# A change to a kernel

A Trainium2 kernel in Tile for eight cores. Each change is traced through the code before it is run; then its result is given, and at the end why.

## The inputs

From the reference program:

~~~python
kernel_name = 'mk_macaron_d2_jaxref_r8_83d8ac'
~~~

The reference program's inputs, by name, type and shape, before any split over the cores:

~~~text
L0_attn_x: bfloat16 [16, 512, 128]
L0_attn_Wq: bfloat16 [128, 128]
L0_attn_bq: bfloat16 [128]
L0_attn_Wk: bfloat16 [128, 128]
L0_attn_bk: bfloat16 [128]
L0_attn_Wv: bfloat16 [128, 128]
L0_attn_bv: bfloat16 [128]
L0_attn_Wo: bfloat16 [128, 128]
L0_attn_bo: bfloat16 [128]
L0_ffn_router_w: bfloat16 [128, 8]
L0_ffn_w1: bfloat16 [8, 128, 256]
L0_ffn_w3: bfloat16 [8, 128, 256]
L0_ffn_w2: bfloat16 [8, 256, 128]
L1_attn_ln_w: bfloat16 [128]
L1_attn_ln_b: bfloat16 [128]
L1_attn_W_qkv: bfloat16 [128, 384]
L1_attn_b_qkv: bfloat16 [384]
L1_attn_W_proj: bfloat16 [128, 128]
L1_attn_b_proj: bfloat16 [128]
L1_ffn_Wg: bfloat16 [128, 8]
L1_ffn_bg: bfloat16 [8]
L1_ffn_W1: bfloat16 [8, 128, 512]
L1_ffn_b1: bfloat16 [8, 512]
L1_ffn_W2: bfloat16 [8, 512, 128]
L1_ffn_b2: bfloat16 [8, 128]
~~~

## The kernel

This version passes the check below.

~~~python
import concourse.bass as bass
import concourse.tile as tile
from concourse import mybir
BF = mybir.dt.bfloat16
HF = mybir.dt.float16
F32 = mybir.dt.float32
AF = mybir.ActivationFunctionType
OP = mybir.AluOpType
AX = mybir.AxisListType
P = 128
NB = 2
NT = 4
T = 512
E = 8
EPS = 1e-5
SCALE = 1.0 / (8.0 ** 0.5)
SHIFT1 = 30.0
def input_shard_spec():
    return {"L0_attn_x": (("core_a", "core_b", "hbm"), None, None)}
class Pipeline:
    def __init__(self):
        self.now = 0
        self.items = []
        self.bg = []
    def at(self, delay, fn):
        self.items.append((self.now + delay, delay, len(self.items), fn))
    def tick(self, steps=1):
        due = sorted((i for i in self.items if i[0] <= self.now), key=lambda i: i[:3])
        self.items = [i for i in self.items if i[0] > self.now]
        for i in due:
            i[3]()
        for _ in range(steps):
            self.step()
        self.now += 1
    def step(self):
        while self.bg:
            ready, gen = self.bg[0]
            if not ready():
                return
            if next(gen, self) is not self:
                return
            self.bg.pop(0)
    def drain_bg(self):
        while self.bg:
            if not self.bg[0][0]():
                self.tick(0)
            self.step()
    def flush(self):
        while self.items:
            self.tick(0)
def kernel(tc, ins, outs):
    nc = tc.nc
    V, S, G, PE, SY = nc.vector, nc.scalar, nc.gpsimd, nc.tensor, nc.sync
    ET = mybir.EngineType
    from contextlib import ExitStack
    ctx = ExitStack()
    with ctx:
        cp = ctx.enter_context(tc.sbuf_pool(name="consts", bufs=1))
        wk = ctx.enter_context(tc.sbuf_pool(name="work", bufs=3))
        sm = ctx.enter_context(tc.sbuf_pool(name="small", bufs=4))
        pp = ctx.enter_context(tc.sbuf_pool(name="probs", bufs=4))
        pmm = ctx.enter_context(tc.psum_pool(name="mm", bufs=1))
        py = ctx.enter_context(tc.psum_pool(name="y", bufs=2))
        pm = ctx.enter_context(tc.psum_pool(name="misc", bufs=2))
        xb = cp.tile([P, NB * NT, P], BF, name="xb")
        rw = cp.tile([P, E], BF, name="rw")
        w1 = cp.tile([P, E, 256], BF, name="w1")
        w3 = cp.tile([P, E, 256], BF, name="w3")
        w2 = cp.tile([P, E, 2, P], BF, name="w2")
        def ldx(b):
            SY.dma_start(out=xb[:, b * NT:(b + 1) * NT, :],
                         in_=ins["L0_attn_x"][b].rearrange("(p t) h -> p t h", t=NT))
        ldx(0)
        SY.dma_start(out=rw[:], in_=ins["L0_ffn_router_w"][:, :])
        for (a, z) in ((0, 2), (2, 8)):
            SY.dma_start(out=w1[:, a:z], in_=ins["L0_ffn_w1"][a:z].rearrange("e h f -> h e f"))
            SY.dma_start(out=w3[:, a:z], in_=ins["L0_ffn_w3"][a:z].rearrange("e h f -> h e f"))
            SY.dma_start(out=w2[:, a:z], in_=ins["L0_ffn_w2"][a:z].rearrange("e (f c) h -> f e c h", f=P))
            if a == 0:
                ldx(1)
        wraw = cp.tile([P, 4, P], BF, name="wraw")
        bcols = cp.tile([P, 6], BF, name="bcols")
        wqkv1 = cp.tile([P, 3 * P], BF, name="wqkv1")
        wproj1 = cp.tile([P, P], BF, name="wproj1")
        bob = cp.tile([P, 2, P], BF, name="bob")
        b2 = cp.tile([E, P], BF, name="b2")
        wgx = cp.tile([P, E], BF, name="wgx")
        wgb = cp.tile([P, E], BF, name="wgb")
        W1x = cp.tile([P, E, 512], BF, name="W1x")
        W1b = cp.tile([P, E, 512], BF, name="W1b")
        W2 = cp.tile([P, E, 4, P], BF, name="W2")
        for i, n in enumerate(("Wq", "Wk", "Wv", "Wo")):
            SY.dma_start(out=wraw[:, i, :], in_=ins["L0_attn_" + n][:, :])
        colsrc = [ins["L0_attn_bq"], ins["L0_attn_bv"],
                  ins["L1_attn_b_qkv"][0:128], ins["L1_attn_b_qkv"][256:384],
                  ins["L1_attn_ln_w"], ins["L1_attn_ln_b"]]
        with nc.allow_non_contiguous_dma(reason="bias columns"):
            for i, s_ in enumerate(colsrc):
                SY.dma_start(out=bcols[:, i:i + 1], in_=s_.rearrange("(p o) -> p o", o=1))
        SY.dma_start(out=bob[:, 0, :], in_=ins["L0_attn_bo"][:].partition_broadcast(P))
        SY.dma_start(out=bob[:, 1, :], in_=ins["L1_attn_b_proj"][:].partition_broadcast(P))
        SY.dma_start(out=wqkv1[:], in_=ins["L1_attn_W_qkv"][:, :])
        SY.dma_start(out=wproj1[:], in_=ins["L1_attn_W_proj"][:, :])
        S.preload_act_table_set("silu_and_others")
        mhalf = cp.tile([P, 8], F32, name="mhalf")
        G.memset(mhalf[:], -0.5)
        ident = cp.tile([P, P], BF, name="ident")
        G.memset(ident[:], 0.0)
        G.affine_select(out=ident[:], in_=ident[:], compare_op=OP.not_equal, fill=1.0, base=0,
                        pattern=[[-1, P]], channel_multiplier=1)
        identh = cp.tile([P, P], HF, name="identh")
        sel = cp.tile([E, E, P], BF, name="sel")
        V.memset(sel[:], 0.0)
        V.tensor_copy(identh[:], ident[:])
        onesz = cp.tile([P, 160], HF, name="onesz")
        vzb = [cp.tile([P, NT * 4, 160], HF, name="vzb%d" % i) for i in range(NB)]
        wgh = cp.tile([P, E], HF, name="wgh")
        W1 = cp.tile([P, E, 512], HF, name="W1")
        cnt = [0]
        def bank():
            i = cnt[0]
            cnt[0] += 1
            return pmm.tile([P, T], F32, name="mb%d" % (i % 4), tag="mb%d" % (i % 4), offset=2048 * (i % 4))[:]
        def pair():
            cnt[0] += cnt[0] % 2
            i = cnt[0]
            cnt[0] += 2
            i = i // 2 % 2
            return pmm.tile([P, 2, T], F32, name="mp%d" % i, tag="mp%d" % i, offset=4096 * i)
        def mm1(out, lhsT, rhs, start=True, stop=True, **kw):
            PE.matmul(out, lhsT, rhs, start=start, stop=stop, **kw)
        pl = Pipeline()
        def stats(src, res):
            st = sm.tile([P, NT, 6], F32, name="st")
            mv = sm.tile([P, NT, 2], F32, name="mv")
            ve = sm.tile([P, NT], F32, name="ve")
            rstd = sm.tile([P, NT], F32, name="rstd")
            for t in range(NT):
                V.bn_stats(st[:, t, :], src[:, t, :])
                V.bn_aggr(mv[:, t, :], st[:, t, :])
                if t == 1:
                    yield
            V.tensor_scalar(ve[:], mv[:, :, 1], EPS, None, OP.add)
            G.tensor_tensor(rstd[:], ve[:], mhalf[:, 0:NT], OP.pow)
            yield
            res += [mv, rstd]
        def normT(src, mv, rs, res, natural=False, const=False, act=False):
            xn = wk.tile([P, NT, P], HF, name="xn")
            tp = pm.tile([P, NT, P], HF, name="tp", tag="misc")
            xT = wk.tile([P, T], HF, name="xT", bufs=4)
            for t in range(NT):
                V.tensor_scalar(xn[:, t, :], src[:, t, :], mv[:, t, 0:1], rs[:, t:t + 1], OP.subtract, OP.mult)
            if const:
                V.memset(xn[:, :, P - 1:P], 1.0)
            yield
            for t in range(NT):
                PE.transpose(tp[:, t, :], xn[:, t, :], identh[:])
            yield
            o, i = (xT[:].rearrange("h (p t) -> h t p", t=NT), tp[:]) if natural else \
                (xT[:], tp[:].rearrange("p t q -> p (t q)"))
            if act:
                S.activation(o, i, AF.Copy)
            else:
                V.tensor_copy(o, i)
            yield
            res.append(xT)
        def route(xT, wr, eps, res):
            lp = pm.tile([P, NT, E], F32, name="lp", tag="misc")
            for t in range(NT):
                mm1(lp[:, t, :], xT[:, t * P:(t + 1) * P], wr[:])
            yield
            l = sm.tile([P, NT, E], F32, name="l")
            V.tensor_copy(l[:], lp[:])
            m8 = sm.tile([P, NT, E], F32, name="m8")
            for t in range(NT):
                V.max(m8[:, t, :], l[:, t, :])
            d = sm.tile([P, NT, E], F32, name="d")
            V.tensor_tensor(d[:], l[:], m8[:, :, 0:1].to_broadcast([P, NT, E]), OP.subtract)
            th = sm.tile([P, NT, E], F32, name="th")
            msk = sm.tile([P, NT, E], F32, name="msk")
            V.tensor_tensor(msk[:], l[:], m8[:, :, 1:2].to_broadcast([P, NT, E]), OP.is_ge)
            yield
            S.activation(th[:], d[:], AF.Tanh, scale=0.5)
            yield
            den = sm.tile([P, NT, E], F32, name="den")
            V.tensor_scalar(den[:], th[:], -1.0, 1.0, OP.mult, OP.add)
            V.reciprocal(den[:], den[:])
            ex = sm.tile([P, NT, E], F32, name="ex")
            V.scalar_tensor_tensor(ex[:], th[:], 1.0, den[:], OP.add, OP.mult)
            em = sm.tile([P, NT, E], F32, name="em")
            V.tensor_tensor(em[:], ex[:], msk[:], OP.mult)
            s2 = sm.tile([P, NT], F32, name="s2")
            V.tensor_reduce(s2[:], em[:], AX.X, OP.add)
            if eps:
                s8 = sm.tile([P, NT], F32, name="s8")
                V.tensor_reduce(s8[:], ex[:], AX.X, OP.add)
                V.scalar_tensor_tensor(s2[:], s8[:], eps, s2[:], OP.mult, OP.add)
            r2 = sm.tile([P, NT], F32, name="r2")
            V.reciprocal(r2[:], s2[:])
            comb = sm.tile([P, NT, E], F32, name="comb")
            V.scalar_tensor_tensor(comb[:], em[:], 0.5, r2[:].unsqueeze(2).to_broadcast([P, NT, E]), OP.mult, OP.mult)
            cb = sm.tile([P, NT, E], HF, name="cb")
            V.tensor_copy(cb[:], comb[:])
            yield
            ctp = pm.tile([E, NT, P], HF, name="ctp", tag="misc")
            for t in range(NT):
                PE.transpose(ctp[:, t, :], cb[:, t, :], identh[:])
            yield
            cT = sm.tile([E, T], HF, name="cT")
            V.tensor_copy(cT[:], ctp[:].rearrange("p t q -> p (t q)"))
            yield
            res += [comb, cT]
        def gate(xT, cT, e, direct):
            bc = pm.tile([P, T], F32, name="bc", tag="misc")
            mm1(bc[:], sel[:, e, :], cT[:])
            xw = wk.tile([P, T], HF, name="xw", bufs=5)
            if direct:
                V.tensor_tensor(xw[:], bc[:], xT[:], OP.mult)
            else:
                cbc = wk.tile([P, T], HF, name="cbc")
                S.activation(cbc[:], bc[:], AF.Copy)
                G.tensor_tensor(xw[:], cbc[:], xT[:], OP.mult)
            return xw
        def ffn0_pre(xin, res, act=False):
            r = []
            yield from stats(xin, r)
            yield from normT(xin, r[0], r[1], r, act=act)
            xT = r[2]
            yield from route(xT, rw, 0.0, r)
            res += [xT, r[4], {e: gate(xT, r[4], e, True) for e in range(2)}]
            yield
        def ffn0(xin, xout, pre, done):
            xT, cT, xw = pre
            y = py.tile([P, NT, P], F32, name="y", tag="y")
            for e in range(E):
                for fc in range(2):
                    g = bank()
                    mm1(g, w1[:, e].rearrange("h (f c) -> h c f", c=2)[:, fc, :], xT[:])
                    sg = wk.tile([P, T], HF, name="sg", bufs=4)
                    S.activation(sg[:], g, AF.Silu)
                    if fc == 0 and e + 2 < E:
                        xw[e + 2] = gate(xT, cT, e + 2, False)
                    def up(e=e, fc=fc, sg=sg):
                        u = bank()
                        mm1(u, w3[:, e].rearrange("h (f c) -> h c f", c=2)[:, fc, :], xw[e][:])
                        h = wk.tile([P, T], HF, name="h", bufs=5)
                        V.tensor_tensor(h[:], u, sg[:], OP.mult)
                        def down():
                            for t in range(NT):
                                mm1(y[:, t, :], h[:, t * P:(t + 1) * P], w2[:, e, fc, :],
                                    start=(e == 0 and fc == 0 and t == 0), stop=(e == E - 1 and fc == 1),
                                    skip_group_check=True)
                            if e == E - 1 and fc == 1:
                                V.tensor_tensor(xout[:], y[:], xin[:], OP.add)
                                done()
                        pl.at(2, down)
                    pl.at(1, up)
                    yield
        def ffn1_pre(x, res):
            r = []
            yield from stats(x, r)
            yield from normT(x, r[0], r[1], r, const=True)
            yield from route(r[2], wgh, 1e-8, r)
            yb = pm.tile([P, NT, P], F32, name="yb", tag="misc")
            for t in range(NT):
                mm1(yb[:, t, :], r[4][:, t * P:(t + 1) * P], b2[:])
            yield
            V.tensor_tensor(x[:], yb[:], x[:], OP.add)
            res += [r[2], r[3]]
        def ffn1(x, pre, done, out_bf=None):
            xT, comb = pre
            for e in range(E):
                ys = []
                for fh in range(2):
                    g = pair()
                    for c in range(2):
                        mm1(g[:, c, :], W1[:, e].rearrange("h (f c) -> h c f", c=4)[:, fh * 2 + c, :], xT[:])
                    h = wk.tile([P, 2, T], HF, name="h1", bufs=4)
                    S.activation(h[:], g[:], AF.Gelu_apprx_tanh)
                    def down(e=e, fh=fh, h=h, ys=ys):
                        if fh == 0:
                            ys.append(py.tile([P, NT, P], F32, name="y1", tag="y"))
                        y = ys[0]
                        for t in range(NT):
                            for c in range(2):
                                mm1(y[:, t, :], h[:, c, t * P:(t + 1) * P], W2[:, e, fh * 2 + c, :],
                                    start=fh == 0 and t == 0 and c == 0, stop=fh == 1 and c == 1,
                                    skip_group_check=True)
                        if fh == 1:
                            dst = x if (out_bf is None or e < E - 1) else out_bf
                            for t in range(NT):
                                V.scalar_tensor_tensor(dst[:, t, :], y[:, t, :], comb[:, t, e:e + 1], x[:, t, :],
                                                       OP.mult, OP.add)
                            if e == E - 1:
                                done()
                    pl.at(2, down)
                    yield
        def qkv(zT, wq, wk_, wv, L, b, res):
            QT = wk.tile([P, 4, T], HF, name="QT", bufs=2)
            KT = wk.tile([P, T], HF, name="KT", bufs=2)
            qa = wk.tile([P, T], HF, name="qa", bufs=2)
            p = pm.tile([P, T], F32, name="qp", tag="misc")
            mm1(p[:], wq[:], zT[:])
            yield
            V.tensor_scalar(qa[:], p[:], bt[:, 2 * L:2 * L + 1], None, OP.add)
            p = pm.tile([P, T], F32, name="kp", tag="misc")
            mm1(p[:], wk_[:], zT[:])
            for s in range(4):
                V.tensor_scalar(QT[:, s, :], qa[:], ms[:, s:s + 1], None, OP.mult)
            yield
            V.tensor_copy(KT[:], p[:])
            vp = pm.tile([P, NT, P], F32, name="vp", tag="misc")
            for t in range(NT):
                mm1(vp[:, t, :], zT[:, t * P:(t + 1) * P], wv)
            yield
            Vz = vzb[b]
            V.tensor_copy(Vz[:].rearrange("p t (s w) -> p (t s) w", w=40)[:, :, 0:8],
                          vp[:].rearrange("p t (h d) -> p (t h) d", d=8))
            res += [QT, KT, Vz]
        def av(acc, lhs, s, kt, rhs, cols, first, last):
            for j in range(4):
                mm1(acc[32 * j:32 * j + 32, cols], lhs(kt * 4 + j, s), rhs(j), start=first, stop=last,
                    skip_group_check=True)
        def ones_l(kj, s):
            return onesz[:, 32 * s:32 * s + 32]
        def proj(O, Z, wo, x, done, natural=False):
            r = wk.tile([P, T], F32, name="r", bufs=2)
            V.reciprocal(r[:], Z[:])
            oT = wk.tile([P, T], HF, name="oT", bufs=2)
            V.tensor_tensor(oT[:], O[:], r[:], OP.mult)
            def fin():
                y = pm.tile([P, NT, P], F32, name="yo", tag="misc")
                for t in range(NT):
                    l = oT[:].rearrange("c (p t) -> c t p", t=NT)[:, t, :] if natural else oT[:, t * P:(t + 1) * P]
                    mm1(y[:, t, :], l, wo)
                V.tensor_tensor(x[:], y[:], x[:], OP.add)
                done()
            pl.at(2, fin)
        def attn0_pre(x, b, res, act=False):
            r = []
            yield from stats(x, r)
            yield from normT(x, r[0], r[1], r, natural=True, act=act)
            G.tensor_tensor(x[:], x[:], bout[:, 0:1, :].to_broadcast([P, NT, P]), OP.add)
            yield from qkv(r[2], wq0, wk0, wv0[:], 0, b, res)
        def attn0(x, pre, done):
            QT, KT, Vz = pre
            O = py.tile([P, T], F32, name="O", tag="y")
            Z = py.tile([P, T], F32, name="Z", tag="y")
            for s in range(4):
                for kp in range(2):
                    Pb = pp.tile([P, 4, 2, 160], BF, name="p0", tag="p0")
                    ws = (160, 160 if kp == 0 else 128)
                    for jj in range(2):
                        g = pair()
                        for kk in range(2):
                            kt = kp * 2 + kk
                            for c in range(2):
                                r = slice(64 * jj + 32 * c, 64 * jj + 32 * c + 32)
                                mm1(g[:, c, kk * 160:kk * 160 + ws[kk]], KT[r, kt * P:(kt + 1) * P],
                                    QT[r, s, kt * P:kt * P + ws[kk]])
                        w_ = sum(ws)
                        S.activation(Pb[:, 2 * jj:2 * jj + 2].rearrange("p j k q -> p j (k q)")[:, :, 0:w_],
                                     g[:, :, 0:w_], AF.Exp, scale=SCALE)
                        if jj == 1:
                            if kp == 0:
                                m4 = mask[:].unsqueeze(1).unsqueeze(1).to_broadcast([P, 4, 2, 160])
                                V.tensor_tensor(Pb[:], Pb[:], m4, OP.mult)
                            else:
                                for kk in range(2):
                                    d = Pb[:, :, kk, 0:ws[kk]]
                                    V.tensor_tensor(d, d, mask[:, 0:ws[kk]].unsqueeze(1).to_broadcast([P, 4, ws[kk]]),
                                                    OP.mult)
                            def unit(s=s, kp=kp, Pb=Pb, ws=ws):
                                for acc, lhs in ((O, lambda kj, s: Vz[:, kj, 32 * s:32 * s + 32]), (Z, ones_l)):
                                    for kk in range(2):
                                        kt = kp * 2 + kk
                                        av(acc, lhs, s, kt, lambda j: Pb[:, j, kk, 0:ws[kk]],
                                           slice(kt * P, kt * P + ws[kk]), s == 0 and kt == 0, s == 3 and kt == 3)
                                if s == 3 and kp == 1:
                                    proj(O, Z, wo0[:], x, done, natural=True)
                            pl.at(3, unit)
                        yield
        def attn1_pre(x, b, res):
            r = []
            yield from stats(x, r)
            mv, rs = r
            vz = sm.tile([P, NT], F32, name="vz")
            V.tensor_tensor(vz[:], rs[:], rs[:], OP.mult)
            V.tensor_tensor(vz[:], vz[:], mv[:, :, 1], OP.mult)
            V.tensor_scalar(vz[:], vz[:], EPS, None, OP.add)
            rs2 = sm.tile([P, NT], F32, name="rs2")
            G.tensor_tensor(rs2[:], vz[:], mhalf[:, 0:NT], OP.pow)
            yield
            yield
            r12 = sm.tile([P, NT], F32, name="r12")
            V.tensor_tensor(r12[:], rs2[:], rs[:], OP.mult)
            yield from normT(x, mv, r12, r)
            for t in range(NT):
                z = wk.tile([P, P], F32, name="z")
                V.tensor_scalar(z[:], x[:, t, :], mv[:, t, 0:1], rs[:, t:t + 1], OP.subtract, OP.mult)
                G.tensor_tensor(z[:], z[:], bout[:, 1, :], OP.add)
                G.tensor_tensor(x[:, t, :], x[:, t, :], z[:], OP.add)
            yield from qkv(r[2], wq1, wk1, wv1[:], 1, b, res)
        def attn1(x, pre, done):
            QT, KT, Vz = pre
            O = py.tile([P, T], F32, name="O", tag="y")
            Z = py.tile([P, T], F32, name="Z", tag="y")
            for s in range(4):
                for kt in range(NT):
                    Pb = pp.tile([P, 4, T], BF, name="p1", tag="p1")
                    for jj in range(2):
                        g = pair()
                        for c in range(2):
                            r = slice(64 * jj + 32 * c, 64 * jj + 32 * c + 32)
                            mm1(g[:, c, :], KT[r, kt * P:(kt + 1) * P], QT[r, s, :])
                        S.activation(Pb[:, 2 * jj:2 * jj + 2, :], g[:], AF.Exp, bias=-SHIFT1, scale=SCALE)
                        if jj == 1:
                            def unit(s=s, kt=kt, Pb=Pb):
                                for acc, lhs in ((O, lambda kj, s: Vz[:, kj, 32 * s:32 * s + 32]), (Z, ones_l)):
                                    av(acc, lhs, s, kt, lambda j: Pb[:, j, :], slice(0, T),
                                       s == 0 and kt == 0, s == 3 and kt == NT - 1)
                                if s == 3 and kt == NT - 1:
                                    proj(O, Z, wproj1[:], x, done)
                            pl.at(2, unit)
                        yield
        wq0 = cp.tile([P, P], BF, name="wq0")
        wk0 = cp.tile([P, P], BF, name="wk0")
        wq1 = cp.tile([P, P], HF, name="wq1")
        wk1 = cp.tile([P, P], HF, name="wk1")
        wv0 = cp.tile([P, P], BF, name="wv0")
        wo0 = cp.tile([P, P], BF, name="wo0")
        wv1 = cp.tile([P, P], HF, name="wv1")
        bc32 = cp.tile([P, 6], F32, name="bc32")
        bt = cp.tile([P, 4], F32, name="bt")
        btb = cp.tile([P, 4], BF, name="btb")
        bout = cp.tile([P, 2, P], F32, name="bout")
        ms = cp.tile([P, 4], F32, name="ms")
        mask = cp.tile([P, 160], BF, name="mask")
        def load_late():
            SY.dma_start(out=wgx[0:P - 1, :], in_=ins["L1_ffn_Wg"][0:P - 1, :])
            SY.dma_start(out=wgx[P - 1:P, :], in_=ins["L1_ffn_bg"][:].rearrange("(o e) -> o e", o=1))
            SY.dma_start(out=wgb[0:P - 1, :], in_=ins["L1_ffn_Wg"][P - 1, :].partition_broadcast(P - 1))
            SY.dma_start(out=b2[:], in_=ins["L1_ffn_b2"][:, :])
            SY.dma_start(out=W1x[0:P - 1], in_=ins["L1_ffn_W1"][:, 0:P - 1, :].rearrange("e h f -> h e f"))
            SY.dma_start(out=W1x[P - 1:P], in_=ins["L1_ffn_b1"][:, :].rearrange("(o e) f -> o e f", o=1))
            SY.dma_start(out=W1b[0:P - 1], in_=ins["L1_ffn_W1"][:, P - 1, :].partition_broadcast(P - 1))
            SY.dma_start(out=W2[:], in_=ins["L1_ffn_W2"][:].rearrange("e (f c) h -> f e c h", f=P))
        def prep():
            G.memset(mask[:], 1.0)
            G.affine_select(out=mask[:], in_=mask[:], compare_op=OP.is_ge, fill=0.0, base=0,
                            pattern=[[1, 160]], channel_multiplier=-1)
            G.affine_select(out=mask[:], in_=mask[:], compare_op=OP.is_ge, fill=0.0, base=31,
                            pattern=[[-1, 160]], channel_multiplier=1)
            V.tensor_reduce(ms[:], ident[:].rearrange("p (j s d) -> p s j d", s=4, d=8), AX.XY, OP.add)
            tpw = pm.tile([P, 4, P], BF, name="tpw", tag="misc")
            for i in range(4):
                PE.transpose(tpw[:, i, :], wraw[:, i, :], ident[:])
            yield
            for i, dst in ((0, wq0), (1, wk0), (2, wv0), (3, wo0)):
                S.activation(dst[:], tpw[:, i, :], AF.Copy)
            V.tensor_copy(bc32[:], bcols[:])
            lb = pm.tile([P, 2], F32, name="lb", tag="misc")
            for i in range(2):
                mm1(lb[:, i:i + 1], wqkv1[:, 2 * i * P:(2 * i + 1) * P], bcols[:, 5:6])
            yield
            V.tensor_tensor(bt[:, 2:4], lb[:], bc32[:, 2:4], OP.add)
            V.tensor_copy(bt[:, 0:2], bc32[:, 0:2])
            V.tensor_copy(btb[:], bt[:])
            for i, dst in ((0, wq1), (1, wk1), (2, wv1)):
                V.tensor_scalar(dst[:], wqkv1[:, i * P:(i + 1) * P], bc32[:, 4:5], None, OP.mult)
            yield
            po = pm.tile([P, 2, P], F32, name="po", tag="misc")
            mm1(po[:, 0, :], btb[:, 1:2].to_broadcast([P, P]), wo0[:])
            mm1(po[:, 1, :], btb[:, 3:4].to_broadcast([P, P]), wproj1[:])
            yield
            V.tensor_tensor(bout[:], po[:], bob[:], OP.add)
            G.memset(wgb[96:P, :], 0.0)
            G.memset(W1b[96:P], 0.0)
            G.memset(onesz[:], 0.0)
            G.memset(onesz[:].rearrange("p (s w) -> p s w", w=40)[:, :, 0:8], 1.0)
            for t_ in vzb:
                G.memset(t_[:], 0.0)
            load_late()
            yield
        def prep_late():
            G.tensor_tensor(wgh[:], wgx[:], wgb[:], OP.subtract)
            yield
            for e in range(E):
                G.tensor_tensor(W1[:, e], W1x[:, e], W1b[:, e], OP.subtract)
                yield
        xs = [cp.tile([P, NT, P], F32, name="xs%d" % b) for b in range(NB)]
        ob = cp.tile([P, NB, NT, P], BF, name="ob")
        every = [cp.tile([P, 8, NT * P], BF, name="every%d" % b) for b in range(NB)]
        out = outs[0]
        def send(b):
            with tc.collective(replica_groups=[list(range(8))], shared_outs=[every[b][:]], sems=1) as cc:
                (recv,) = cc.sems
                cc.remote_dma_broadcast_einops(every[b][:], ob[:, b].rearrange("p t h -> p (t h)"), remote_sem=recv,
                                               repeat="R p f -> S p R f")
                cc.wait_inc(recv, 16, acquire=[every[b][:]])
            for r in range(0, 8, 2):
                SY.dma_start(out=out[:].rearrange("(r b) (p t) h -> b p r t h", b=NB, t=NT)[b, :, r:r + 2],
                             in_=every[b][:, r:r + 2, :].rearrange("p r (t h) -> p r t h", t=NT))
        xin = [xb[:, b * NT:(b + 1) * NT, :] for b in range(NB)]
        stages = [
            (lambda b, r, a: ffn0_pre(xin[b], r, act=a), lambda b, p, d: ffn0(xin[b], xs[b], p, d)),
            (lambda b, r, a: attn0_pre(xs[b], b, r, act=a), lambda b, p, d: attn0(xs[b], p, d)),
            (lambda b, r, a: ffn0_pre(xs[b], r, act=a), lambda b, p, d: ffn0(xs[b], xs[b], p, d)),
            (lambda b, r, a: ffn1_pre(xs[b], r), lambda b, p, d: ffn1(xs[b], p, d)),
            (lambda b, r, a: attn1_pre(xs[b], b, r), lambda b, p, d: attn1(xs[b], p, d)),
            (lambda b, r, a: ffn1_pre(xs[b], r), lambda b, p, d: ffn1(xs[b], p, d, ob[:, b])),
        ]
        K = len(stages)
        finished = {(b, -1) for b in range(NB)}
        def add_bg(b, k, act):
            pre[b, k] = []
            pl.bg.append((lambda: (b, k - 1) in finished, stages[k][0](b, pre[b, k], act)))
        with tc.manual_schedule(engines={ET.PE, ET.Activation, ET.DVE, ET.Pool}):
            pre = {}
            G.affine_select(out=sel[:], in_=sel[:], compare_op=OP.not_equal, fill=1.0, base=0,
                            pattern=[[-1, E], [0, P]], channel_multiplier=1)
            add_bg(0, 0, False)
            pl.drain_bg()
            for k in range(K):
                for b in range(NB):
                    nb, nk = (1, k) if b == 0 else (0, k + 1)
                    if nk < K:
                        add_bg(nb, nk, k in (0, 2))
                    if k == 0 and b == 0:
                        pl.bg.append((lambda: True, prep()))
                    if k == 1 and b == 0:
                        pl.bg.append((lambda: True, prep_late()))
                    def done(b=b, k=k):
                        finished.add((b, k))
                        if k == K - 1:
                            send(b)
                    for _ in stages[k][1](b, pre[b, k], done):
                        pl.tick()
                    pl.drain_bg()
            pl.flush()
~~~

## The check

Each version is built for the chip and then run in the instruction-level simulator with its race detector on. The run must end, and the outputs must be finite and agree with the reference within bounds. A version can fail by a data race, a semaphore race, a deadlock, NaN or inf, wrong values, a read of memory that it has not written, or a refusal by the build. The simulator fills memory that was never written with NaN and refuses most reads of bytes that still belong to an earlier tile. Tile gives a tile its slot at its first write; tiles of one tag take their slots in the order in which the code first writes them, while other ready work may be reordered; a deadlock over slots is found when the kernel is built.

## Change 1, to the kernel above

~~~diff
--- before.py
+++ after.py
@@ -83,7 +83,7 @@
         wqkv1 = cp.tile([P, 3 * P], BF, name="wqkv1")
         wproj1 = cp.tile([P, P], BF, name="wproj1")
         bob = cp.tile([P, 2, P], BF, name="bob")
-        b2 = cp.tile([E, P], BF, name="b2")
+        b2 = cp.tile([P, P], BF, name="b2")
         wgx = cp.tile([P, E], BF, name="wgx")
         wgb = cp.tile([P, E], BF, name="wgb")
         W1x = cp.tile([P, E, 512], BF, name="W1x")
@@ -109,8 +109,12 @@
         G.affine_select(out=ident[:], in_=ident[:], compare_op=OP.not_equal, fill=1.0, base=0,
                         pattern=[[-1, P]], channel_multiplier=1)
         identh = cp.tile([P, P], HF, name="identh")
-        sel = cp.tile([E, E, P], BF, name="sel")
+        sel = cp.tile([P, E, P], BF, name="sel")
+        cTb = [cp.tile([P, T], HF, name="cTb%d" % i) for i in range(4)]
+        ncT = [0]
         V.memset(sel[:], 0.0)
+        for t_ in cTb[0:2]:
+            V.memset(t_[:], 0.0)
         V.tensor_copy(identh[:], ident[:])
         onesz = cp.tile([P, 160], HF, name="onesz")
         vzb = [cp.tile([P, NT * 4, 160], HF, name="vzb%d" % i) for i in range(NB)]
@@ -206,8 +210,9 @@
             for t in range(NT):
                 PE.transpose(ctp[:, t, :], cb[:, t, :], identh[:])
             yield
-            cT = sm.tile([E, T], HF, name="cT")
-            V.tensor_copy(cT[:], ctp[:].rearrange("p t q -> p (t q)"))
+            cT = cTb[ncT[0] % 4]
+            ncT[0] += 1
+            V.tensor_copy(cT[0:E, :], ctp[:].rearrange("p t q -> p (t q)"))
             yield
             res += [comb, cT]
         def gate(xT, cT, e, direct):
@@ -296,7 +301,7 @@
                     pl.at(2, down)
                     yield
         def qkv(zT, wq, wk_, wv, L, b, res):
-            QT = wk.tile([P, 4, T], HF, name="QT", bufs=2)
+            QT = wk.tile([P, 8, T], HF, name="QT", bufs=2)
             KT = wk.tile([P, T], HF, name="KT", bufs=2)
             qa = wk.tile([P, T], HF, name="qa", bufs=2)
             p = pm.tile([P, T], F32, name="qp", tag="misc")
@@ -309,6 +314,8 @@
                 V.tensor_scalar(QT[:, s, :], qa[:], ms[:, s:s + 1], None, OP.mult)
             yield
             V.tensor_copy(KT[:], p[:])
+            for s in range(4, 8):
+                V.tensor_scalar(QT[:, s, :], qa[:], ms[:, s:s + 1], None, OP.mult)
             vp = pm.tile([P, NT, P], F32, name="vp", tag="misc")
             for t in range(NT):
                 mm1(vp[:, t, :], zT[:, t * P:(t + 1) * P], wv)
@@ -325,9 +332,15 @@
             return onesz[:, 32 * s:32 * s + 32]
         def proj(O, Z, wo, x, done, natural=False):
             r = wk.tile([P, T], F32, name="r", bufs=2)
-            V.reciprocal(r[:], Z[:])
+            o = wk.tile([P, T], F32, name="o", bufs=2)
             oT = wk.tile([P, T], HF, name="oT", bufs=2)
-            V.tensor_tensor(oT[:], O[:], r[:], OP.mult)
+            V.tensor_copy(r[:], Z[:])
+            V.tensor_copy(o[:], O[:])
+            def norm(c):
+                V.reciprocal(r[:, c], r[:, c])
+                V.tensor_tensor(oT[:, c], o[:, c], r[:, c], OP.mult)
+            for i in range(4):
+                pl.at(i + 1, lambda i=i: norm(slice(i * P, i * P + P)))
             def fin():
                 y = pm.tile([P, NT, P], F32, name="yo", tag="misc")
                 for t in range(NT):
@@ -335,7 +348,7 @@
                     mm1(y[:, t, :], l, wo)
                 V.tensor_tensor(x[:], y[:], x[:], OP.add)
                 done()
-            pl.at(2, fin)
+            pl.at(6, fin)
         def attn0_pre(x, b, res, act=False):
             r = []
             yield from stats(x, r)
@@ -355,21 +368,23 @@
                         for kk in range(2):
                             kt = kp * 2 + kk
                             for c in range(2):
-                                r = slice(64 * jj + 32 * c, 64 * jj + 32 * c + 32)
+                                r = slice(64 * c, 64 * c + 64)
                                 mm1(g[:, c, kk * 160:kk * 160 + ws[kk]], KT[r, kt * P:(kt + 1) * P],
-                                    QT[r, s, kt * P:kt * P + ws[kk]])
+                                    QT[r, 4 * jj + s, kt * P:kt * P + ws[kk]])
                         w_ = sum(ws)
-                        S.activation(Pb[:, 2 * jj:2 * jj + 2].rearrange("p j k q -> p j (k q)")[:, :, 0:w_],
+                        S.activation(Pb[:, jj::2].rearrange("p j k q -> p j (k q)")[:, :, 0:w_],
                                      g[:, :, 0:w_], AF.Exp, scale=SCALE)
+                        eng = G if jj == 0 else V
+                        if kp == 0:
+                            d = Pb[:, jj::2]
+                            eng.tensor_tensor(d, d, mask[:].unsqueeze(1).unsqueeze(1).to_broadcast([P, 2, 2, 160]),
+                                              OP.mult)
+                        else:
+                            for kk in range(2):
+                                d = Pb[:, jj::2, kk, 0:ws[kk]]
+                                eng.tensor_tensor(d, d, mask[:, 0:ws[kk]].unsqueeze(1).to_broadcast([P, 2, ws[kk]]),
+                                                  OP.mult)
                         if jj == 1:
-                            if kp == 0:
-                                m4 = mask[:].unsqueeze(1).unsqueeze(1).to_broadcast([P, 4, 2, 160])
-                                V.tensor_tensor(Pb[:], Pb[:], m4, OP.mult)
-                            else:
-                                for kk in range(2):
-                                    d = Pb[:, :, kk, 0:ws[kk]]
-                                    V.tensor_tensor(d, d, mask[:, 0:ws[kk]].unsqueeze(1).to_broadcast([P, 4, ws[kk]]),
-                                                    OP.mult)
                             def unit(s=s, kp=kp, Pb=Pb, ws=ws):
                                 for acc, lhs in ((O, lambda kj, s: Vz[:, kj, 32 * s:32 * s + 32]), (Z, ones_l)):
                                     for kk in range(2):
@@ -411,9 +426,9 @@
                     for jj in range(2):
                         g = pair()
                         for c in range(2):
-                            r = slice(64 * jj + 32 * c, 64 * jj + 32 * c + 32)
-                            mm1(g[:, c, :], KT[r, kt * P:(kt + 1) * P], QT[r, s, :])
-                        S.activation(Pb[:, 2 * jj:2 * jj + 2, :], g[:], AF.Exp, bias=-SHIFT1, scale=SCALE)
+                            r = slice(64 * c, 64 * c + 64)
+                            mm1(g[:, c, :], KT[r, kt * P:(kt + 1) * P], QT[r, 4 * jj + s, :])
+                        S.activation(Pb[:, jj::2, :], g[:], AF.Exp, bias=-SHIFT1, scale=SCALE)
                         if jj == 1:
                             def unit(s=s, kt=kt, Pb=Pb):
                                 for acc, lhs in ((O, lambda kj, s: Vz[:, kj, 32 * s:32 * s + 32]), (Z, ones_l)):
@@ -434,13 +449,13 @@
         bt = cp.tile([P, 4], F32, name="bt")
         btb = cp.tile([P, 4], BF, name="btb")
         bout = cp.tile([P, 2, P], F32, name="bout")
-        ms = cp.tile([P, 4], F32, name="ms")
+        ms = cp.tile([P, 8], F32, name="ms")
         mask = cp.tile([P, 160], BF, name="mask")
         def load_late():
             SY.dma_start(out=wgx[0:P - 1, :], in_=ins["L1_ffn_Wg"][0:P - 1, :])
             SY.dma_start(out=wgx[P - 1:P, :], in_=ins["L1_ffn_bg"][:].rearrange("(o e) -> o e", o=1))
             SY.dma_start(out=wgb[0:P - 1, :], in_=ins["L1_ffn_Wg"][P - 1, :].partition_broadcast(P - 1))
-            SY.dma_start(out=b2[:], in_=ins["L1_ffn_b2"][:, :])
+            SY.dma_start(out=b2[0:E, :], in_=ins["L1_ffn_b2"][:, :])
             SY.dma_start(out=W1x[0:P - 1], in_=ins["L1_ffn_W1"][:, 0:P - 1, :].rearrange("e h f -> h e f"))
             SY.dma_start(out=W1x[P - 1:P], in_=ins["L1_ffn_b1"][:, :].rearrange("(o e) f -> o e f", o=1))
             SY.dma_start(out=W1b[0:P - 1], in_=ins["L1_ffn_W1"][:, P - 1, :].partition_broadcast(P - 1))
@@ -451,7 +466,7 @@
                             pattern=[[1, 160]], channel_multiplier=-1)
             G.affine_select(out=mask[:], in_=mask[:], compare_op=OP.is_ge, fill=0.0, base=31,
                             pattern=[[-1, 160]], channel_multiplier=1)
-            V.tensor_reduce(ms[:], ident[:].rearrange("p (j s d) -> p s j d", s=4, d=8), AX.XY, OP.add)
+            V.tensor_reduce(ms[:], ident[:].rearrange("p (j s d) -> p s j d", s=8, d=8), AX.XY, OP.add)
             tpw = pm.tile([P, 4, P], BF, name="tpw", tag="misc")
             for i in range(4):
                 PE.transpose(tpw[:, i, :], wraw[:, i, :], ident[:])
@@ -475,6 +490,9 @@
             yield
             V.tensor_tensor(bout[:], po[:], bob[:], OP.add)
             G.memset(wgb[96:P, :], 0.0)
+            G.memset(b2[:], 0.0)
+            for t_ in cTb[2:4]:
+                G.memset(t_[:], 0.0)
             G.memset(W1b[96:P], 0.0)
             G.memset(onesz[:], 0.0)
             G.memset(onesz[:].rearrange("p (s w) -> p s w", w=40)[:, :, 0:8], 1.0)
~~~

### Trace

**1. Inventory, in diff order.**
- `b2` goes from 8 to 128 partitions.
- `sel` goes to 128 partitions. Four constants `cTb[0..3]` [128, 512] HF and a counter `ncT` are new. V zeroes `sel` and `cTb[0:2]`.
- `route` writes `cT[0:E, :]` of a rotating constant instead of an `sm` tile.
- `QT` grows to 8 planes, and planes 4 to 7 are written after the `KT` copy.
- `proj` copies Z and O to SBUF (`r`, new tag `o`), then normalises four column blocks at delays 1 to 4. `fin` moves from delay 2 to 6.
- `attn0` takes 64-row operands, plane `4 * jj + s` and slices `Pb[:, jj::2]`. The mask is split, G for jj=0 and V for jj=1.
- `attn1` gets the same operand and slice change.
- `ms` becomes [128, 8], reduced with s=8. The `b2` DMA writes 8 rows. `prep` zeroes `b2` and `cTb[2:4]` on G.

**2. `sel`, and gates over 128 rows.** Do rows 8 to 127 contribute? `V.memset(sel[:], 0.0)` covers all rows. The affine_select value is p - e, zero only at p = e with e in 0..7, so rows from 8 up keep 0. The matmul `sel[:, e, :]` [128,128] by `cT[:]` [128,512] now contracts 128 rows. Rows 8 to 127 of cT must be finite, because zero times NaN would be NaN. That depends on the memsets, taken next.

**3. `cTb` initialisation by trip.** Routes run in the order (b,k) = (0,0), (1,0), (0,2), (1,2), (0,3), (1,3), (0,5), (1,5), giving indices 0,1,2,3,0,1,2,3. Indices 0 and 1 are zeroed before the manual region. Index 2 is first used by pre(0,2), which is queued while attn0 of batch 1 runs. `prep()` is queued at k=0, b=0 and finished by that trip's `pl.drain_bg()`, so `for t_ in cTb[2:4]: G.memset` is traced earlier. Only rows 0 to 7 are rewritten later, leaving the others zero.

**4. `cTb` reuse.** Route 5 writes cTb[0], last read by the gates of ffn0(0,0). Route 7 writes cTb[2], last read by ffn0(0,2). Both readers are earlier in program order, and the dependency on a constant tile is tracked as for any tile. While ffn0(1,2) reads cTb[3], pre(0,3) writes cTb[0]. There is no overlap and no backward wait.

**5. `b2`.** `G.memset(b2[:], 0.0)` precedes `load_late()` in `prep`, and the DMA then writes rows 0 to 7 of the same tile, a tracked write after write. The `yb` matmul takes `r[4]` [128,128] and `b2[:]` [128,128]. With r = [mv, rstd, xT, comb, cT], index 4 is still cT. The zero rows add nothing.

**6. `ms`.** In `"p (j s d) -> p s j d"` with s=8 and d=8, j is 2. The reduction over j,d gives ms[p,s] = 1 when (p // 8) % 8 == s. Its output [128,8] matches the tile. It is written in `prep`, before pre(1,1) or pre(0,1) reach `qkv`. pre(0,1) is queued at k=0, b=1, after `prep` has drained.

**7. Head mapping.** Rows `64 * c` to `64 * c + 64` with plane 4jj+s leave head 8c + 4jj + s. In 32-row blocks of four heads that is block j = 2c + jj, local head s. The exponent writes `Pb[:, jj::2]`: c=0 goes to jj and c=1 to jj+2, which is 2c + jj. First trip jj=0: blocks 0 and 2. jj=1: blocks 1 and 3. `av` reads `Pb[:, j]` with output partitions 32j and Vz local slot s, so it agrees. The last trip s=3, jj=1, c=1 uses plane 7 and head 15. The other 56 rows of QT are zero, so the scores equal those of an 8-row product.

**8. QT readiness.** Planes 4 to 7 are written from `qa` after a yield. Nothing else rewrites that `qa`, which has two slots and one new tile per qkv. `drain_bg` finishes the generator before attention starts. In PSUM, `kp` is read by the KT copy before `vp` is first written, as before.

**9. PE row tiles and banks.** Could the two 64-row tiles write one bank? `g` is [P, 2, 512] fp32, so c=0 fills one 2 KiB bank and c=1 the next. Both kk halves of a bank share a row tile. The Trainium skill's PSUM page faults different row tiles writing one bank at once, and that does not arise here. Start partitions are 0 and 64, at legal row positions. The next use of these banks follows the ScalarE read.

**10. Mask split.** G reads and writes SBUF only. For kp=0, `d` has free dims 2, 2, 160 with steps 640, 160, 1, and the mask broadcasts to [128,2,2,160]: three free dims. Neither leaves its row, as jj=1 ends at block 3. For kp=1, kk=1, ws=128, only columns 0 to 127 are touched, and 160+128=288 were written by the exponent. G covers blocks 0,2 and V covers 1,3, so they share no bytes. The `unit` matmuls are traced after both and depend on both. Can G's queue close a cycle? Each G multiply needs only an earlier exponent, which needs earlier PE work. If overlap is tracked coarsely, the jj=1 exponent waits for an earlier G multiply, which still points backwards.

**11. `proj` timing.** Let the last attn0 yield be at tick n. The last unit runs at n+3 and copies Z and O at once. Norm blocks run at n+4 to n+7 and `fin` at n+9. Column blocks 0, 128, 256, 384 cover all 512, so the strided natural read in `fin` finds every byte written. Work added inside a callback lands in the new `self.items`, and no tick is skipped.

**12. PSUM tag `y`, two slots.** O and Z hold both. The next attention's first unit is registered at n+2 and due at n+5, after the copies at n+3. After attn0(1), ffn0's first down is at n+4. For attn1 the last unit is n+2, the next attention's first unit n+4, and ffn1's first down n+3. Each comes after the releasing copies in program order.

**13. Tag `misc` and the later `fin`.** Could `yo` meet two held slots? The bg generator next in line waits on `(b, k - 1) in finished`, which this very `fin` sets, so it holds nothing. Gates open and consume `bc` within one call. `fin` at n+9 falls inside the following stage's 16 or more yields, and otherwise `drain_bg` ticks until ready. x is therefore updated before its next pre reads it.

**14. `r`, `o`, `oT`.** Each has two slots, and the next proj comes at least 16 ticks later. In-place reciprocal of identical slices is elementwise and safe. The inputs start in one quadrant.

**15. Space.** Growth is 8192 for QT, 4096 for `o`, and zero net for cTb, since the old cT used 4 × 1024. Constants sum to about 93 KB, work 65 KB, small 6.4 KB, probs 26.6 KB: about 191 KB against roughly 213 KB usable. It fits, with more than 20 KB over.

**16. Weighing.** No fault was found. The riskiest new access is the 128-row read of `cT` beyond row 7, closed by the `V.memset(t_[:], 0.0)` and `G.memset(t_[:], 0.0)` loops, each traced before the first use of its buffers. What remains is the builder's handling of the stepped slice `jj::2`, whose pattern is legal on its face. The forecast is a pass.

Verdict before the run: it passes the check (chance of passing: 88 in 100).

### Result

The version passed the check.

## Why change 1 passed

A near version deadlocked:

~~~text
concourse.bass_interp.DeadlockException: Deadlock detected!
Tile O_1185 (needed by I-1272, InstMatmult from kernel.py::135) is waiting for a slot of tag 'y' of pool 'y' (bufs=2); all of that tag's slots are held by O_883, Z_884.
If the tiles on a line above must be live at the same time, raise bufs= for their tag or give some of them another tag.
Core 0, ins I-1273, InstMatmult from kernel.py::135 deadlocked waiting for instruction I-1272, InstMatmult from kernel.py::135 to start in instruction I-1273
Core 0, ins I-1274, InstMatmult from kernel.py::135 deadlocked waiting for instruction I-1273, InstMatmult from kernel.py::135 to start in instruction I-1274
[cut]
~~~

From that version to this one:

~~~diff
--- before.py
+++ after.py
@@ -333,8 +333,11 @@
         def proj(O, Z, wo, x, done, natural=False):
             r = wk.tile([P, T], F32, name="r", bufs=2)
+            o = wk.tile([P, T], F32, name="o", bufs=2)
             oT = wk.tile([P, T], HF, name="oT", bufs=2)
+            V.tensor_copy(r[:], Z[:])
+            V.tensor_copy(o[:], O[:])
             def norm(c):
-                V.reciprocal(r[:, c], Z[:, c])
-                V.tensor_tensor(oT[:, c], O[:, c], r[:, c], OP.mult)
+                V.reciprocal(r[:, c], r[:, c])
+                V.tensor_tensor(oT[:, c], o[:, c], r[:, c], OP.mult)
             for i in range(4):
                 pl.at(i + 1, lambda i=i: norm(slice(i * P, i * P + P)))
@@ -391,5 +394,5 @@
                                 if s == 3 and kp == 1:
                                     proj(O, Z, wo0[:], x, done, natural=True)
-                            pl.at(4, unit)
+                            pl.at(3, unit)
                         yield
         def attn1_pre(x, b, res):
~~~

The rule comes from the code and the message. Tag `y` has two slots. Inside `manual_schedule`, a tile's last read must not be queued behind work that waits for the write that needs its slot.

Call the last attn0 body tick n. The unit at `pl.at(3, unit)` runs at n+3, and there `proj` at once issues `V.tensor_copy(r[:], Z[:])` and `V.tensor_copy(o[:], O[:])`. The next attn0's first unit is registered at n+2 and writes its O at n+5. The delayed `norm` blocks, n+4 to n+7, touch only SBUF.

In the near version the unit ran at n+4, and `norm` read Z and O directly at n+5 to n+8. The next batch's first unit came at n+6, with two blocks still to be issued. Its O found both slots held, as the message says: O_1185 waits on O_883 and Z_884. Likely the last block, at n+8, sat on V behind the jj=1 mask multiply of the same trip, which needed an exponent of matmuls queued on PE behind that unit. The message does not print that half.

Delay 3 matters too (not run alone). ffn0's first `down` falls at n+4. With delay 4 both would be due in that tick, and the sort puts `down` (delay 2) ahead of the unit (delay 4), so `y` would be wanted before the copies.

On a chip. No chip run of this version is shown, and a pass in the simulator leaves that open.

The trace in hindsight. The forecast was right. Step 12 decided it: copies at n+3, next unit at n+5, ffn0's first `down` at n+4. For attn1 the figures are n+2, n+4 and n+3. All recount correctly. So do the 2c + jj mapping in step 7, the eight routes in step 3, and the 65 KB and 26.6 KB in step 15. Step 16 ranks the 128-row `cT` read as the riskiest access, though the near version shows that slot release in `proj` was the tighter place. The pass settles the doubt over the `jj::2` slice for builder and simulator.

To carry over. When PSUM reads are deferred by ticks under a manual schedule, compute the tick of the last read of each two-slot tile and of the next first write of that tag, for every following stage, including the sort order when both fall in one tick.
